# A change to a kernel

A Trainium2 kernel in raw Bass. Each change is traced through the code before it is run; then its result is given, and at the end why.

## The inputs

From the reference program:

~~~python
kernel_name = 'mk_adaln_d1_jaxref_r4_6be65d'
~~~

The reference program's inputs, by name, type and shape:

~~~text
L0_attn_x: float32 [2, 2048, 256]
L0_attn_Wq: float32 [256, 256]
L0_attn_Wk: float32 [256, 256]
L0_attn_Wv: float32 [256, 256]
L0_attn_Wo: float32 [256, 256]
L0_ffn_w1s: float32 [256, 1024]
L0_ffn_w2s: float32 [256, 1024]
L0_ffn_w3s: float32 [1024, 256]
L0_ffn_W1: float32 [8, 256, 1024]
L0_ffn_W2: float32 [8, 256, 1024]
L0_ffn_W3: float32 [8, 1024, 256]
L0_ffn_Wg: float32 [256, 8]
L0_c: float32 [2, 256]
L0_wmod: float32 [256, 1536]
~~~

## The kernel

This version passes the check below. Parts that the changes do not touch are left out, as marked.

~~~python
import concourse.bass as bass
from concourse import mybir
from contextlib import ExitStack
F32 = mybir.dt.float32
F32R = mybir.dt.float32r
BF16 = mybir.dt.bfloat16
F16 = mybir.dt.float16
I32 = mybir.dt.int32
U32 = mybir.dt.uint32
ALU = mybir.AluOpType
ACT = mybir.ActivationFunctionType
AX = mybir.AxisListType
ds = bass.ds
P = 128
B, S, D = 2, 2048, 256
T = B * S
KD = D // P
H, HD = 16, 16
F = 1024
KF = F // P
E = 8
CHUNKS = T // P
TILE = 256
SUB = TILE // P
STEPS = T // TILE
TILES_MAX = T // TILE + E
SORTED = (TILES_MAX + 1) * TILE
XROW = D + 2
EPS = 1e-5
MASKED = -1e30
RING = 3
LOADS = 9
# ... lines 33 to 39 stand in the diff
    def __call__(self, ins):
        ins.then_inc(self.sem, 1)
        self.n += 1
    def wait(self):
        self.eng.wait_ge(self.sem, self.passed + self.n)
    def step(self, ins):
        self(ins)
        self.wait()
class Tensors:
    def __init__(self, nc, stack):
        self.nc, self.stack = nc, stack
    def sb(self, name, shape, dtype=F32):
        return self.stack.enter_context(self.nc.sbuf_tensor(name, shape, dtype))
    def ps(self, name, shape):
# ... lines 54 to 69 stand in the diff
def setup(nc, g, dram):
    with ExitStack() as stack:
        t = Tensors(nc, stack)
        cond = t.sb("cond", [P, KD, B])
        cond_e = t.sb("cond_e", [P, KD, B])
        cond_silu = t.sb("cond_silu", [P, KD, B])
        cond_wide, wmod = g.cond_wide, g.wmod
        wqkv = t.sb("wqkv", [P, KD, 3 * D])
        zeros = g.zeros
        number = t.sb("number", [P, CHUNKS], I32)
        col_ps = t.ps("col_ps", [P, 512])
        cond_in, wmod_in, wq_in = (t.sem(n) for n in ("cond_in", "wmod_in", "wq_in"))
        act_done, col_done = (t.sem(n) for n in ("s_act_done", "s_col_done"))
        silu_done, dve_own, pool_own, zeroed = (
            t.sem(n) for n in ("silu_done", "s_dve_own", "s_pool_own", "zeroed"))
        pad_out = g.pad_out
        with nc.Block() as block:
            @block.sync
            def _(sp):
# ... lines 89 to 102 left out
                sp.dma_start(dram["v"][0:P, :].rearrange("p (a b) -> p a b", a=2),
                             zeros[:, 0:2, 0:H * VROW // 4].rearrange("p a b -> p a b").bitcast(BF16)
                             ).then_inc(pad_out, 16)
                sp.wait_ge(cond_in, 16)
            @block.gpsimd
            def _(pool):
                order = OwnOrder(pool, pool_own)
                order.step(nc.gpsimd.memset(zeros[:], 0.0))
                order.step(nc.gpsimd.iota(number[:, 0:SUB], pattern=[[P, SUB]], base=T, channel_multiplier=1))
                order.step(nc.gpsimd.tensor_copy(zeros[:, :, D], number[:, 0:SUB]))
                pool.sem_inc(zeroed, 1)
                order.step(nc.gpsimd.iota(number[:], pattern=[[P, CHUNKS]], base=0, channel_multiplier=1))
                order(nc.gpsimd.tensor_copy(g.x[:, :, D], number[:]))
                for b in range(B):
                    order(nc.gpsimd.memset(g.x[:, b * CHUNKS // B:(b + 1) * CHUNKS // B, D + 1:XROW], float(b)))
                order(nc.gpsimd.memset(g.ident[:], 0.0))
# ... lines 119 to 124 stand in the diff
                    pattern=[[-1, P]], channel_multiplier=1))
                order(nc.gpsimd.tensor_copy(g.identb[:], g.ident[:]))
                for m in range(2):
                    for head in range(2):
                        prev = g.mask[:, m, head * 256:head * 256 + P]
                        own = g.mask[:, m, head * 256 + P:head * 256 + 2 * P]
                        if m == 0:
                            order(nc.gpsimd.memset(prev, MASKED))
                        else:
                            order(nc.gpsimd.affine_select(
                                out=prev, in_=prev, compare_op=ALU.is_gt, fill=MASKED, base=0,
                                pattern=[[1, P]], channel_multiplier=-1))
                        order(nc.gpsimd.affine_select(
                            out=own, in_=own, compare_op=ALU.is_ge, fill=MASKED, base=0,
                            pattern=[[-1, P]], channel_multiplier=1))
                order.wait()
# ... lines 141 to 149 left out
            def _(dve):
                order = OwnOrder(dve, dve_own)
                dve.wait_ge(act_done, 1)
                order.step(nc.vector.tensor_scalar(cond_e[:], cond_e[:], 1.0, None, ALU.add))
                order.step(nc.vector.reciprocal(cond_e[:], cond_e[:]))
                order.step(nc.vector.tensor_tensor(cond_silu[:], cond[:], cond_e[:], ALU.mult))
# ... lines 156 to 160 left out
                order(nc.vector.tensor_scalar(g.scale_a[:], cols[:, 1].rearrange("p m b -> p b m"),
                                              1.0, None, ALU.add))
                dve.wait_ge(act_done, 3)
                order(nc.vector.scalar_tensor_tensor(
                    g.wqkv_lo[:, :, 0:D], wqkv[:, :, 0:D], HD ** -0.5, g.wqkv_hi[:, :, 0:D].bitcast(F32),
                    ALU.mult, ALU.subtract))
                order(nc.vector.tensor_tensor(g.wqkv_lo[:, :, D:3 * D], wqkv[:, :, D:3 * D],
                                              g.wqkv_hi[:, :, D:3 * D].bitcast(F32), ALU.subtract))
                order.wait()
            @block.tensor
            def _(pe):
                pe.wait_ge(silu_done, 1)
                pe.wait_ge(wmod_in, 16)
                for n in range(2 * KD):
                    for k in range(KD):
                        last = nc.tensor.matmul(col_ps[:, n * B:(n + 1) * B], wmod[:, k, n * P:(n + 1) * P],
                                                cond_silu[:, k, :], start=(k == 0), stop=(k == KD - 1))
                last.then_inc(col_done, 1)
def load_tokens(sp, g, dram, m, u):
    sp.dma_start(g.x[:, ds(m * SUB, SUB), 0:D],
                 dram["x"][ds(m * TILE, TILE), :].rearrange("(s p) d -> p s d", p=P)).then_inc(g.x_in[u], 16)
def project(nc, g, dram):
    with ExitStack() as stack:
        t = Tensors(nc, stack)
        xn = t.sb("xn", [P, 2, SUB, D])
        h_t = t.sb("h_t", [P, 2, KD, TILE])
        h_hi = t.sb("h_hi", [P, 2, KD, TILE], F32R)
        h_lo = t.sb("h_lo", [P, 2, KD, TILE], F32R)
        qk, v_rows, qk_out, v_out = g.qk, g.v_rows, g.qk_out, g.v_out
# ... lines 190 to 205 stand in the diff
        def steps(eng, body):
            with eng.Fori(0, STEPS // 2 - 2) as k:
                for u in range(2):
                    body(2 * k + u, u, k, None)
            for k in range(STEPS // 2 - 2, STEPS // 2):
                for u in range(2):
                    body(2 * k + u, u, k, 2 * k + u)
        def inside(n, ahead):
            return n is None or n + ahead < STEPS
        with nc.Block() as block:
            @block.sync
            def _(sp):
                for m in range(2, 4):
                    sp.wait_ge(x_in[m % 2], 16)
                    load_tokens(sp, g, dram, m, m % 2)
                def body(n, u, k, last):
                    if inside(last, 4):
# ... lines 223 to 230 left out
                    if last == STEPS - 2:
                        sp.wait_ge(g.pad_out, 32)
                        sp.wait_ge(qk_out[0], 16 * 2)
                        sp.wait_ge(v_out[0], 16 * 2)
                        load_chunk(sp, g, dram, 0, 0)
                steps(sp, body)
                sp.wait_ge(g.wo_in, 32)
            @block.gpsimd
            def _(pool):
                pool.sem_inc(s["qk_split"], 2)
                pool.sem_inc(s["v_rest_ready"], 2)
                pool.sem_inc(s["v_split"], 2)
                for u in range(2):
                    pool.sem_inc(qk_out[u], 16)
                    pool.sem_inc(v_out[u], 16)
                for u in range(2):
# ... lines 247 to 254 stand in the diff
                for m in range(3):
                    per = find_rstd(m, m % 2, m * per)
                def body(n, u, k, last):
                    if inside(last, 3):
                        find_rstd(n + 3, 1 - u, (n + 3) * per)
                    pool.wait_ge(s["v_1"], n + 1)
                    for c in range(SUB):
                        last_ins = nc.gpsimd.tensor_tensor(
                            v_rows[:, u, c, :, 2 * HD:3 * HD], v_rest[:, c].rearrange("p (h d) -> p h d", h=H),
                            v_rows[:, u, c, :, HD:2 * HD], ALU.subtract)
                    last_ins.then_inc(s["v_split"], 1)
                steps(pool, body)
            @block.scalar
            def _(act):
                def evacuate_h(m, u, batch):
                    act.wait_ge(s["h_transposed"], m + 1)
                    for kd in range(KD):
# ... lines 272 to 274 left out
                        last_ins = nc.scalar.activation(h_hi[:, u, kd], h_ps[:, kd], ACT.Identity, bias=sh, scale=sc)
                    last_ins.then_inc(s["hi_ready"], 1)
# ... lines 277 to 284 left out
                def body(n, u, k, last):
                    if inside(last, 1):
# ... lines 287 to 289 left out
                    for half in range(2):
                        last_ins = nc.scalar.activation(
                            qk[:, u, 0, 2 * half:2 * half + 2].rearrange("p m t -> p (m t)"),
                            qk_ps[:, u, half], ACT.Copy)
                    last_ins.then_inc(s["qk_hi"], 1)
                    act.wait_ge(s["v_done"], n + 1)
                    act.wait_ge(v_out[u], 16 * (k + 1))
                    nc.scalar.activation(v_rows[:, u, :, :, 0:HD], v_ps[:, u].rearrange("p c (h d) -> p c h d", h=H),
                                         ACT.Copy).then_inc(s["v_0"], 1)
                steps(act, body)
            @block.vector
            def _(dve):
                def take_stats(m, u, k, passed):
                    order = OwnOrder(dve, s["dve_own"], passed)
                    dve.wait_ge(x_in[u], 16 * (k + 1))
                    apart(nc, g)
                    for c in range(SUB):
                        order(nc.vector.bn_stats(stats[:, u, c], g.x[:, ds(m * SUB + c, 1), 0:D].rearrange("p a d -> p (a d)")))
# ... lines 308 to 320 stand in the diff
                    for c in range(SUB):
                        last_ins = nc.vector.tensor_scalar(
                            xn[:, u, c], g.x[:, ds(m * SUB + c, 1), 0:D].rearrange("p a d -> p (a d)"),
                            mean_var[:, u, c, 0:1], rstd[:, u, c:c + 1], ALU.subtract, ALU.mult)
                    last_ins.then_inc(s["xn_ready"], 1)
                def rest_of_h(m, u):
                    dve.wait_ge(s["hi_ready"], m + 1)
                    nc.vector.tensor_tensor(h_lo[:, u], h_t[:, u], h_hi[:, u].bitcast(F32),
                                            ALU.subtract).then_inc(s["lo_ready"], 1)
                per = take_stats(0, 0, 0, 0)
                take_stats(1, 1, 0, per)
                normalise(0, 0)
                take_stats(2, 0, 1, 2 * per)
                normalise(1, 1)
                rest_of_h(0, 0)
                def body(n, u, k, last):
                    if inside(last, 1):
                        rest_of_h(n + 1, 1 - u)
                    if inside(last, 2):
                        dve.wait_ge(s["h_transposed"], n + 1)
                        normalise(n + 2, u)
                    if inside(last, 3):
                        take_stats(n + 3, 1 - u, k + 1 + u, (n + 3) * per)
                    dve.wait_ge(s["qk_hi"], n + 1)
                    for half in range(2):
                        last_ins = nc.vector.tensor_tensor(
                            qk[:, u, 1, 2 * half:2 * half + 2].rearrange("p m t -> p (m t)"), qk_ps[:, u, half],
                            qk[:, u, 0, 2 * half:2 * half + 2].rearrange("p m t -> p (m t)").bitcast(F32), ALU.subtract)
                    last_ins.then_inc(s["qk_split"], 1)
                    dve.wait_ge(s["v_0"], n + 1)
                    dve.wait_ge(s["v_split"], n + 2)
                    nc.vector.tensor_tensor(
                        v_rest[:].rearrange("p c (h d) -> p c h d", h=H),
                        v_ps[:, u].rearrange("p c (h d) -> p c h d", h=H), v_rows[:, u, :, :, 0:HD],
                        ALU.subtract).then_inc(s["v_rest_ready"], 1)
# ... lines 356 to 360 left out
            def _(pe):
                def transpose_h(m, u):
                    pe.wait_ge(s["xn_ready"], m + 1)
                    for kd in range(KD):
                        for c in range(SUB):
                            last_ins = nc.tensor.transpose(h_ps[:, kd, c * P:(c + 1) * P],
                                                           xn[:, u, c, kd * P:(kd + 1) * P], g.ident[:])
                    last_ins.then_inc(s["h_transposed"], 1)
                pe.wait_ge(g.wmod_rest_in, 16)
                for b in range(B):
                    for half in range(2):
                        for k in range(KD):
                            last_ins = nc.tensor.matmul(
# ... lines 374 to 376 left out
                    last_ins.then_inc(s["rows_done"], 1)
                transpose_h(0, 0)
                pe.wait_ge(s["rows_used"], B)
                def body(n, u, k, last):
                    pe.wait_ge(s["lo_ready"], n + 1)
                    if inside(last, 1):
# ... lines 383 to 389 left out
                    for c in range(SUB):
                        cols = slice(c * P, (c + 1) * P)
                        last_ins = products(nc, v_ps[:, u, c],
# ... lines 393 to 395 left out
                    last_ins.then_inc(s["v_done"], 1)
                steps(pe, body)
def products(nc, out, operands, done):
    n = len(operands)
    for i, (l_hi, l_lo, r_hi, r_lo) in enumerate(operands):
        nc.tensor.matmul(out, l_lo, r_hi, start=(i == 0), stop=False)
        nc.tensor.matmul(out, l_hi, r_lo, start=False, stop=False)
        last = nc.tensor.matmul(out, l_hi, r_hi, start=False, stop=(i == n - 1))
    if done is not None:
        last.then_inc(done, 1)
    return last
# ... lines 407 to 412 left out
        sp.dma_start(g.k_stack[rows, r].bitcast(F32), k).then_inc(g.qkv_in[r], 16)
    sp.dma_start(g.v_win[:, r], dram["v"][ds(c * P, 2 * P), :].rearrange("(w p) n -> p w n", p=P)
                 ).then_inc(g.qkv_in[r], 16)
def attend(nc, g, dram):
    with ExitStack() as stack:
        t = Tensors(nc, stack)
        q_stack, k_stack, v_win, qkv_in = g.q_stack, g.k_stack, g.v_win, g.qkv_in
        sign, size = (g.raw[:, i * B * D:(i + 1) * B * D].rearrange("p (b d) -> p b d", b=B) for i in range(2))
        neg_max = t.sb("neg_max", [P, RING, 2])
        probs = t.sb("probs", [P, 2, 2, 2 * P])
        pt_hi = t.sb("pt_hi", [P, 2, 4, P], F16)
        pt_lo = t.sb("pt_lo", [P, 2, 4, P], F16)
        inverse = t.sb("inverse_sums", [P, 2, PAIRS])
        att_raw = t.sb("att_raw", [P, 2, PAIRS, HD])
        att = t.sb("att", [P, 2, PAIRS, HD])
        att_t = t.sb("att_t", [P, KD, P])
# ... lines 429 to 437 stand in the diff
        h_mul = t.sb("h_mul", [P, D])
        h = t.sb("h2", [P, RING, D])
        h_t = t.sb("h2_t", [P, KD, P])
        s_ps = t.ps("s_ps", [P, RING, 512])
        pt_ps = t.ps("pt_ps", [P, 2, 512])
        o_ps = t.ps("o_ps", [P, 2, 512])
        rows_ps = t.ps("rows_ps", [P, 512])
# ... lines 445 to 453 stand in the diff
                body(c, c % RING, c // RING)
            with eng.Fori(0, (CHUNKS - 5) // RING) as k:
                for v in range(RING):
                    body(2 + v + RING * k, (2 + v) % RING, k + (2 + v) // RING)
            for c in range(CHUNKS - 3, CHUNKS + 2):
                body(c, c % RING, c // RING)
        def within(c, back=0, ahead=0):
            return not isinstance(c, int) or back <= c < CHUNKS + back - ahead
        def flat(a):
            return a.rearrange("p a d -> p (a d)")
        with nc.Block() as block:
            @block.sync
            def _(sp):
                for c in range(1, RING):
                    for u in range(2):
                        stores = 2 if c < RING - 1 else STEPS // 2 + 1
# ... lines 470 to 476 left out
                def body(c, r, turn):
                    if within(c, back=2):
# ... lines 479 to 481 left out
                    if within(c, ahead=RING):
                        sp.wait_ge(s["pv_done"], PAIRS * (c + 1) + 2)
                        load_chunk(sp, g, dram, c + RING, r)
                    if isinstance(c, int) and c < 2:
                        pad("h_sorted", D, c)
                    if isinstance(c, int) and CHUNKS - 3 <= c < CHUNKS - 1:
                        pad("x_sorted", XROW, c - (CHUNKS - 3))
                    if isinstance(c, int) and c == CHUNKS - 1:
                        load_weights(sp, g, dram["w1s"], dram["w2s"], dram["w3s"], g.shared_in)
                chunks(body, sp)
                for r in range(RING):
                    sp.wait_ge(h_out[r], 16 * ((CHUNKS - 1 - r) // RING + 2))
                sp.wait_ge(zero_out, 16 * 2 * SUB)
            @block.gpsimd
            def _(pool):
                for name, n in (("p_transposed", 2), ("pv_done", 2), ("o_used", 2), ("att_transposed", 1),
                                ("logits_used", 2)):
# ... lines 499 to 505 stand in the diff
                        order = OwnOrder(pool, s["pool_own"], OWN * (c - 2) + ROOT)
                        slot, its_turn = (r + 1) % RING, turn - (r < 2)
                        batch = (c - 2) // (CHUNKS // B)
                        pool.wait_ge(s["xn_ready"], c - 1)
                        order.step(nc.gpsimd.tensor_tensor(h_mul[:], xn[:], flat(g.scale_b[:, ds(batch, 1), :]),
                                                           ALU.mult))
                        pool.wait_ge(h_out[slot], 16 * (its_turn + 1))
                        nc.gpsimd.tensor_tensor(h[:, slot], h_mul[:], flat(g.shift_b[:, ds(batch, 1), :]),
                                                ALU.add).then_inc(s["h_ready"], 1)
                    if within(c, back=1):
                        x = flat(g.x[:, ds(c - 1, 1), 0:D])
# ... lines 517 to 524 stand in the diff
                def exps(n, p, r):
                    act.wait_ge(s["max_ready"], n + 1)
                    act.wait_ge(s["p_transposed"], n + 1)
                    for i in range(2):
                        ins = nc.scalar.activation(probs[:, p % 2, i], s_ps[:, r, i * 2 * P:(i + 1) * 2 * P],
                                                   ACT.Exp, bias=neg_max[:, r, i:i + 1])
                    ins.then_inc(s["exp_done"], 1)
                exps(0, 0, 0)
                def body(c, r, turn):
                    for p in range(PAIRS):
                        n = PAIRS * c + p
                        if within(c, ahead=(p == PAIRS - 1)):
                            exps(n + 1, p + 1, (PAIRS * r + p + 1) % RING)
                        if p == 3 and within(c, back=1):
                            act.wait_ge(s["att_transposed"], c + 1)
                            nc.scalar.activation(att_t[:].rearrange("p k t -> p (k t)"), rows_ps[:, 0:D],
                                                 ACT.Copy).then_inc(s["att_t_ready"], 1)
                        if p == 6 and within(c, back=2):
                            act.wait_ge(s["h_transposed"], c - 1)
                            nc.scalar.activation(h_t[:].rearrange("p k t -> p (k t)"), rows_ps[:, 0:D],
                                                 ACT.Copy).then_inc(s["h_t_ready"], 1)
                        if within(c):
                            act.wait_ge(s["p_transposed"], n + 3)
                            act.wait_ge(s["pv_done"], n + 1)
                            nc.scalar.activation(pt_hi[:, p % 2].rearrange("p a t -> p (a t)"), pt_ps[:, p % 2],
                                                 ACT.Copy).then_inc(s["hi_done"], 1)
                chunks(body, act)
            @block.vector
            def _(dve):
# ... lines 554 to 557 left out
                def sum_parts(c, half):
                    dve.wait_ge(s["pv_done"], PAIRS * c + 4 * half + 4 + 2)
                    o = o_ps[:, half, 0:PAIRS * VROW].rearrange("p (h c) -> p h c", h=PAIRS)
                    nc.vector.tensor_reduce(
                        att_raw[:, half], o[:, :, 0:3 * HD].rearrange("p h (a d) -> p h d a", a=3), AX.X, ALU.add)
                    nc.vector.reciprocal(inverse[:, half], o[:, :, 3 * HD]).then_inc(s["o_used"], 1)
                def divide(c, half):
                    dve.wait_ge(s["o_used"], 2 * c + half + 1 + 2)
                    if half == 0:
                        dve.wait_ge(s["att_transposed"], c + 1)
                    nc.vector.tensor_tensor(
                        att[:, half], att_raw[:, half], inverse[:, half].unsqueeze(2).broadcast_to([P, PAIRS, HD]),
                        ALU.mult).then_inc(s["att_ready"], 1)
                def gate(c):
                    dve.wait_ge(s["projected"], c)
                    nc.vector.tensor_tensor(gated[:], rows_ps[:, D:2 * D],
                                            flat(g.gate_a[:, ds((c - 1) // (CHUNKS // B), 1), :]),
                                            ALU.mult).then_inc(s["gated_ready"], 1)
                def statistics(c):
                    dve.wait_ge(s["x_ready"], c)
# ... lines 578 to 591 stand in the diff
                                            ALU.subtract, ALU.mult).then_inc(s["xn_ready"], 1)
                def keep_logits(c):
                    dve.wait_ge(s["logits_done"], c - 1)
                    nc.vector.tensor_copy(flat(g.logits[:, ds(c - 2, 1), :]), rows_ps[:, D:D + E]
                                          ).then_inc(s["logits_used"], 1)
                order = OwnOrder(dve, gates_own)
                for gate_rows in (g.gate_a, g.gate_b):
                    order.step(nc.vector.tensor_scalar(sign[:], gate_rows[:], 0.0, 2.0, ALU.is_ge, ALU.mult))
                    order.step(nc.vector.tensor_scalar(sign[:], sign[:], 1.0, None, ALU.subtract))
                    order.step(nc.vector.tensor_tensor(size[:], gate_rows[:], sign[:], ALU.mult))
                    order.step(nc.vector.tensor_scalar(size[:], size[:], 0.25, None, ALU.max))
                    order.step(nc.vector.tensor_tensor(gate_rows[:], size[:], sign[:], ALU.mult))
                order(nc.vector.tensor_tensor(g.gate_step[:], g.gate_b[:, 1, :], g.gate_b[:, 0, :], ALU.subtract))
                row_max(0, 0)
                row_max(1, 1)
                def body(c, r, turn):
                    for p in range(PAIRS):
# ... lines 609 to 614 stand in the diff
                            divide(c - 1, 1)
                        if p == 2 and within(c, back=2):
# ... lines 617 to 637 stand in the diff
                def which_mask(c):
                    per = CHUNKS // B
                    which = (c + per - 1) // per - c // per
                    return which if isinstance(which, int) else pe.snap(pe.to_reg(which), min_val=0, max_val=1)
                def scores(n, p, r, turn, mask, guard=True):
                    bank = (PAIRS * r + p) % RING
                    if p == 0:
                        pe.wait_ge(qkv_in[r], 16 * LOADS * (turn + 1))
                    if guard:
                        pe.wait_ge(s["exp_done"], n - 2)
                    nc.tensor.matmul(s_ps[:, bank], g.identb[:], flat(g.mask[:, ds(mask, 1), :]),
                                     start=True, stop=False)
                    for i in range(2):
                        ins = nc.tensor.matmul(s_ps[:, bank, i * 2 * P:(i + 1) * 2 * P], q_stack[:, r, 2 * p + i],
                                               k_stack[:, r, 2 * p + i], start=False, stop=(i == 1))
                    ins.then_inc(s["scored"], 1)
                def transpose_probs(n, p):
                    pe.wait_ge(s["exp_done"], n + 1)
                    for i in range(2):
                        for w in range(2):
                            ins = nc.tensor.transpose(pt_ps[:, p % 2, (2 * i + w) * P:(2 * i + w + 1) * P],
                                                      probs[:, p % 2, i, w * P:(w + 1) * P], g.ident[:])
                    ins.then_inc(s["p_transposed"], 1)
                def weigh(c, n, p, r):
                    pe.wait_ge(s["lo_done"], n + 1)
# ... lines 663 to 665 left out
                    for i in range(2):
                        head = 2 * p + i
                        col = (head % PAIRS) * VROW
                        for w in range(2):
                            for part, pt in enumerate((pt_lo, pt_hi)):
# ... lines 671 to 689 left out
                def body(c, r, turn):
                    mask = which_mask(c) if within(c) else None
                    for p in range(PAIRS):
                        n = PAIRS * c + p
                        q = p + RING
                        if p == 4 and within(c, back=1):
                            pe.wait_ge(s["att_t_ready"], c)
                            multiply_rows(att_t, g.wo, D, "projected")
                        if p == 7 and within(c, back=2):
                            pe.wait_ge(s["h_t_ready"], c - 1)
                            multiply_rows(h_t, g.wg, E, "logits_done")
                        if q < PAIRS:
                            if within(c):
                                scores(n + RING, q, r, turn, mask)
                        elif within(c, ahead=1):
# ... lines 705 to 707 left out
                        if within(c, ahead=(p == PAIRS - 1)):
                            transpose_probs(n + 1, p + 1)
                        if p == 2 and within(c, back=1):
                            pe.wait_ge(s["att_ready"], 2 * c)
                            pe.wait_ge(s["logits_used"], c)
                            transpose_rows(att[:].rearrange("p a h d -> p (a h d)"), "att_transposed")
                        if p == 5 and within(c, back=2):
                            pe.wait_ge(s["h_ready"], c - 1)
                            if within(c, back=1):
                                pe.wait_ge(s["gated_ready"], c)
                            transpose_rows(h[:, (r + 1) % RING], "h_transposed")
                        if within(c):
                            weigh(c, n, p, r)
                chunks(body, pe)
def route(nc, g, dram):
    with ExitStack() as stack:
# ... lines 724 to 730 left out
        whole = t.sb("whole", [P, E], I32)
# ... lines 732 to 736 left out
        hi_done, lo_done, eight_ready, chosen, ranked, own = (
            t.sem("r_" + n) for n in ("hi_done", "lo_done", "eight_ready", "chosen", "ranked", "own"))
        with nc.Block() as block:
# ... lines 740 to 743 left out
            def _(act):
                for i in range(3):
                    act.wait_ge(g.shared_in, 48)
                    cols = slice(i * KD * F, (i + 1) * KD * F)
                    nc.scalar.activation(g.w_hi[:, 0, cols], g.raw[:, cols], ACT.Copy).then_inc(hi_done, 1)
            @block.gpsimd
            def _(pool):
                for e in range(E):
                    nc.gpsimd.memset(less_eight[:, e:e + 1], float(e - E))
# ... lines 753 to 758 left out
                for i in range(1, 3):
                    pool.wait_ge(hi_done, i + 1)
                    cols = slice(i * KD * F, (i + 1) * KD * F)
                    nc.gpsimd.tensor_tensor(g.w_lo[:, 0, cols], g.raw[:, cols], g.w_hi[:, 0, cols].bitcast(F32),
                                            ALU.subtract).then_inc(lo_done, 1)
                pool.wait_ge(lo_done, 2)
            @block.vector
            def _(dve):
                order = OwnOrder(dve, own)
# ... lines 768 to 773 left out
                order.step(nc.vector.tensor_tensor(held[:], onehot[:], experts, ALU.mult))
# ... lines 775 to 777 left out
                dve.wait_ge(hi_done, 1)
                order(nc.vector.tensor_tensor(g.w_lo[:, 0, 0:KD * F], g.raw[:, 0:KD * F],
                                              g.w_hi[:, 0, 0:KD * F].bitcast(F32), ALU.subtract))
# ... lines 781 to 785 left out
                while d < CHUNKS:
                    order(nc.vector.tensor_tensor(sums[:, 1 - now, d:], sums[:, now, d:], sums[:, now, :CHUNKS - d],
                                                  ALU.add))
                    order.step(nc.vector.tensor_copy(sums[:, 1 - now, :d], sums[:, now, :d]))
                    now, d = 1 - now, 2 * d
                order.step(nc.vector.tensor_scalar(tiles[:], sums[:, now, CHUNKS - 1], float(TILE - 1), None, ALU.add))
                order.step(nc.vector.tensor_copy(whole[:], tiles[:]))
                order.step(nc.vector.tensor_scalar(whole[:], whole[:], TILE.bit_length() - 1, None,
                                                   ALU.logical_shift_right))
# ... lines 795 to 798 left out
                while d < E:
                    order(nc.vector.tensor_tensor(tile_sums[:, 1 - at, d:], tile_sums[:, at, d:],
                                                  tile_sums[:, at, :E - d], ALU.add))
                    order.step(nc.vector.tensor_copy(tile_sums[:, 1 - at, :d], tile_sums[:, at, :d]))
                    at, d = 1 - at, 2 * d
                order(nc.vector.memset(bounds[:, 0:1], float(STEPS)))
                order(nc.vector.tensor_scalar(bounds[:, 1:], tile_sums[:, at], float(STEPS), None, ALU.add))
                order.step(nc.vector.tensor_tensor(tiles[:], tile_sums[:, at], tiles[:], ALU.subtract))
                order(nc.vector.tensor_copy(g.bounds[:], bounds[:]))
                order(nc.vector.tensor_scalar(tiles[:], tiles[:], float(TILE), None, ALU.mult))
                order.step(nc.vector.tensor_tensor(sums[:, now], sums[:, now], counts[:], ALU.subtract))
                order.step(nc.vector.tensor_tensor(sums[:, now], sums[:, now],
                                                   rank_ps[:, 0:CHUNKS * E].rearrange("p (c e) -> p c e", e=E), ALU.add))
                order.step(nc.vector.tensor_tensor(sums[:, now], sums[:, now],
                                                   tiles[:].unsqueeze(1).broadcast_to(wide), ALU.add))
                order.step(nc.vector.tensor_tensor(sums[:, now], sums[:, now], onehot[:], ALU.mult))
                order.step(nc.vector.tensor_reduce(top[:], sums[:, now], AX.X, ALU.add))
# ... lines 816 to 833 left out
def experts(nc, g, dram):
    with ExitStack() as stack:
# ... lines 836 to 851 left out
        names = ("scattered", "index_h_ready", "index_x_ready", "h_transposed", "h_hi_ready", "h_ready", "gu_done", "gelu_done",
                 "mul_done", "a_hi_done", "a_ready", "y_done", "x_ready", "y_used", "x_rows_out", "x_rows_free", "x_in", "gates_ready", "raw_in",
# ... lines 854 to 856 left out
        def tiles(eng, body, before=None):
# ... lines 858 to 878 left out
        with nc.Block() as block:
            @block.sync
            def _(sp):
                def body(i, slot, nxt, routed, last):
                    snap = (lambda v: v) if isinstance(i, int) else (lambda v: sp.snap(sp.to_reg(v)))
                    scattered = snap(SUB * 16 * (i + 1))
                    at = snap((i + 1 - STEPS if routed or last else i + 1) * TILE)
                    x_at = snap((i - STEPS) * TILE)
                    sp.wait_ge(s["h_transposed"], i + 1)
                    if not routed:
                        sp.wait_ge(s["scattered"], scattered)
                    load_rows(sp, g, dram, "h_sorted" if routed or last else "h_rows", at)
# ... lines 891 to 901 left out
            def _(pool):
# ... lines 903 to 907 left out
                def apart_on_pool(cell):
                    return nc.gpsimd.tensor_tensor(g.scrap[:, cell:cell + 1], g.scrap[:, 1:2], g.scrap[:, 1:2], ALU.add)
# ... lines 910 to 924 left out
                def body(i, slot, nxt, routed, last):
                    if not routed and not last:
                        scatter_h(i + 1)
                    if nxt is not None:
                        for p in range(PIECES):
                            pool.wait_ge(s["hi_split"], PIECES * nxt + p + 1)
                            cols = slice(p * PIECE, (p + 1) * PIECE)
                            ins = nc.gpsimd.tensor_tensor(g.w_lo[:, 1 - slot, cols], g.raw[:, cols],
                                                          g.w_hi[:, 1 - slot, cols].bitcast(F32), ALU.subtract)
# ... lines 934 to 936 left out
                    pool.wait_ge(s["x_ready"], i + 1)
# ... lines 938 to 955 left out
            def _(act):
                def evacuate_h(i):
                    act.wait_ge(s["h_transposed"], i + 1)
                    nc.scalar.activation(h_hi[:], h_ps[:], ACT.Copy).then_inc(s["h_hi_ready"], 1)
                def body(i, slot, nxt, routed, last):
# ... lines 961 to 974 left out
            def _(dve):
                def rest_of_h(i):
                    dve.wait_ge(s["h_hi_ready"], i + 1)
                    nc.vector.tensor_tensor(h_lo[:], h_ps[:], h_hi[:].bitcast(F32), ALU.subtract).then_inc(s["h_ready"], 1)
                def body(i, slot, nxt, routed, last):
                    def low(j):
                        dve.wait_ge(s["a_hi_done"], KF * i + j + 1)
                        nc.vector.tensor_tensor(a_lo[:, j], a[:, j % 3], a_hi[:, j].bitcast(F32),
                                                ALU.subtract).then_inc(s["a_ready"], 1)
                    for j in range(KF):
                        dve.wait_ge(s["gelu_done"], KF * i + j + 1)
                        nc.vector.tensor_tensor(a[:, j % 3], gelu[:, j % 2], gu_ps[:, j % 4, TILE:2 * TILE],
                                                ALU.mult).then_inc(s["mul_done"], 1)
# ... lines 988 to 993 left out
                    if routed:
                        dve.wait_ge(s["x_in"], 16 * (i + 1))
                        for c in range(SUB):
                            ins = nc.vector.scalar_tensor_tensor(
                                gates[:, c], g.gate_step[:], x_rows[:, c, D + 1:XROW], g.gate_b[:, 0, :],
                                ALU.mult, ALU.add)
# ... lines 1000 to 1006 left out
                    for c in range(SUB):
                        ins = nc.vector.tensor_tensor(gated[:, c, 0:D], y_ps[:, c, 0:D], gate(c), ALU.mult)
# ... lines 1009 to 1013 left out
                    nc.vector.tensor_tensor(x_rows[:, :, 0:n], x[:, :, 0:n], gated[:, :, 0:n],
                                            ALU.add).then_inc(s["x_ready"], 1)
# ... lines 1016 to 1020 left out
            def _(pe):
                def transpose_h(i):
# ... lines 1023 to 1027 left out
                    ins.then_inc(s["h_transposed"], 1)
# ... lines 1029 to 1032 left out
                def body(i, slot, nxt, routed, last):
# ... lines 1034 to 1040 left out
                                     [(*weights(slot, which, kd, cols, F), h_hi[:, kd], h_lo[:, kd])
                                      for kd in range(KD)], s["gu_done"] if which else None)
                    transpose_h(i + 1)
                    pe.wait_ge(s["y_used"], i + 1)
                    for k in range(KF):
                        pe.wait_ge(s["a_ready"], KF * i + k + 1)
                        w_hi, w_lo = weights(slot, 2, k, slice(0, D), D)
                        for c in range(SUB):
                            cols = slice(c * P, (c + 1) * P)
                            out = y_ps[:, c, 0:D]
                            nc.tensor.matmul(out, a_lo[:, k, cols], w_hi, start=(k == 0), stop=False)
                            nc.tensor.matmul(out, a_hi[:, k, cols], w_lo, start=False, stop=False)
                            ins = nc.tensor.matmul(out, a_hi[:, k, cols], w_hi, start=False, stop=(k == KF - 1))
                    ins.then_inc(s["y_done"], 1)
                transpose_h(0)
                tiles(pe, body, lambda e: pe.wait_ge(s["lo_split"], e + 1))
class Globals:
# ... lines 1058 to 1064 stand in the diff
        self.gate_b = t.sb("gate_b", [P, B, D])
        self.raw = t.sb("w_raw", [P, 3 * KD * F])
        self.shared_in = t.sem("shared_in")
        self.gate_step = t.sb("gate_step", [P, D])
    def for_attention(self, t):
        self.identb = t.sb("identb", [P, P], BF16)
        self.mask = t.sb("mask", [P, 2, 512], BF16)
        self.zeros = t.sb("zeros", [P, SUB, XROW])
        self.wmod = self.raw[:, 0:KD * 6 * D].rearrange("p (k n) -> p k n", k=KD)
        self.cond_wide = self.raw[:, KD * 6 * D:KD * (6 * D + B * P)].rearrange("p (k b n) -> p k b n", k=KD, b=B)
        self.x_in = [t.sem(f"x_in{u}") for u in range(2)]
        self.wmod_rest_in, self.wo_in, self.pad_out = (t.sem(n) for n in ("wmod_rest_in", "wo_in", "pad_out"))
        self.qk = t.sb("qk_hilo", [P, 2, 2, 4, TILE], F32R)
        self.v_rows = t.sb("v_rows", [P, 2, SUB, H, VROW], BF16)
        self.qk_out = [t.sem(f"qk_out{u}") for u in range(2)]
        self.v_out = [t.sem(f"v_out{u}") for u in range(2)]
# ... lines 1081 to 1093 left out
    def for_experts(self, t):
        self.slots = t.sb("slots", [P, CHUNKS], U32)
        self.bounds = t.sb("bounds", [P, E + 1], I32)
# ... lines 1097 to 1100 left out
        self.before = t.sb("before", [P, P])
# ... lines 1102 to 1141 left out
~~~

## The check

Each version is built for the chip and then run in the instruction-level simulator with its race detector on. The run must end, and the outputs must be finite and agree with the reference within bounds. A version can fail by a data race, a semaphore race, a deadlock, NaN or inf, wrong values, a read of memory that it has not written, or a refusal by the build. The simulator fills memory that was never written with NaN and refuses most reads of bytes that still belong to an earlier tile.

## Change 1, to the kernel above

~~~diff
--- before.py
+++ after.py
@@ -33,7 +33,7 @@
 VROW = 50
 VCOLS = 3 * HD + 1
 PAIRS = H // 2
-RSQRT_MAGIC = 0x5F3759DF + 1
+RSQRT_MAGIC = float(0x5F3759DF)
 class OwnOrder:
     def __init__(self, eng, sem, passed=0):
         self.eng, self.sem, self.passed, self.n = eng, sem, passed, 0
@@ -54,16 +54,16 @@
         return self.stack.enter_context(self.nc.psum_tensor(name, shape, F32))
     def sem(self, name):
         return self.stack.enter_context(self.nc.semaphore(name))
-def rsqrt(nc, order, y, guess, v, t, g):
+def rsqrt(nc, order, y, variance, v, t, g):
     n = y.shape[-1]
-    order.step(nc.gpsimd.tensor_tensor(y.bitcast(I32), guess, g.magic[:, 0:n], ALU.add))
-    for i in range(3):
+    order.step(nc.gpsimd.tensor_tensor(v, variance, g.eps[:, 0:n], ALU.add))
+    order(nc.gpsimd.tensor_tensor(y, v, g.minus_half[:, 0:n], ALU.pow))
+    order.step(nc.gpsimd.tensor_tensor(v, v, g.minus_half[:, 0:n], ALU.mult))
+    for i in range(1):
         order.step(nc.gpsimd.tensor_tensor(t, y, y, ALU.mult))
         order.step(nc.gpsimd.tensor_tensor(t, t, v, ALU.mult))
         order.step(nc.gpsimd.tensor_tensor(t, t, g.three_halves[:, 0:n], ALU.add))
         last = nc.gpsimd.tensor_tensor(y, y, t, ALU.mult)
-        if i < 2:
-            order.step(last)
     return last
 def apart(nc, g):
     nc.vector.tensor_copy(g.scrap[:, 0:1], g.scrap[:, 1:2])
@@ -119,6 +119,8 @@
                 order(nc.gpsimd.memset(g.mask[:], 0.0))
                 order(nc.gpsimd.memset(g.magic[:], RSQRT_MAGIC))
                 order(nc.gpsimd.memset(g.scrap[:], 0.0))
+                order(nc.gpsimd.memset(g.eps[:], EPS))
+                order(nc.gpsimd.memset(g.minus_half[:], -0.5))
                 order.step(nc.gpsimd.memset(g.three_halves[:], 1.5))
                 order.step(nc.gpsimd.affine_select(
                     out=g.ident[:], in_=g.ident[:], compare_op=ALU.not_equal, fill=1.0, base=0,
@@ -190,16 +192,14 @@
         v_rest = t.sb("v_rest", [P, SUB, D])
         stats = t.sb("stats", [P, 2, SUB, 6])
         mean_var = t.sb("mean_var", [P, 2, SUB, 2])
-        var = t.sb("var", [P, 2, SUB])
-        minus_half_var = t.sb("minus_half_var", [P, 2, SUB])
-        guess = t.sb("guess", [P, 2, SUB], I32)
+        newv = t.sb("newv", [P, 2, SUB])
         rstd = t.sb("rstd", [P, 2, SUB])
         newt = t.sb("newt", [P, 2, SUB])
         h_ps = t.ps("h_ps", [P, KD, TILE])
         qk_ps = t.ps("qk_ps", [P, 2, 2, 512])
         v_ps = t.ps("v_ps", [P, 2, SUB, D])
         x_in = g.x_in
-        names = ("guess_ready", "rstd_ready", "xn_ready", "h_transposed", "hi_ready", "lo_ready",
+        names = ("var_ready", "rstd_ready", "xn_ready", "h_transposed", "hi_ready", "lo_ready",
                  "qk_done", "v_done", "qk_hi", "qk_split", "v_0", "v_1", "v_rest_ready", "v_split", "rows_done", "rows_used", "dve_own",
                  "pool_own")
         s = {n: t.sem("p_" + n) for n in names}
@@ -247,8 +247,8 @@
                     nc.gpsimd.memset(v_rows[:, u, :, :, 3 * HD:VROW], 1.0)
                 def find_rstd(m, u, passed):
                     order = OwnOrder(pool, s["pool_own"], passed)
-                    pool.wait_ge(s["guess_ready"], m + 1)
-                    rsqrt(nc, order, rstd[:, u], guess[:, u], minus_half_var[:, u], newt[:, u],
+                    pool.wait_ge(s["var_ready"], m + 1)
+                    rsqrt(nc, order, rstd[:, u], mean_var[:, u, :, 1], newv[:, u], newt[:, u],
                           g).then_inc(s["rstd_ready"], 1)
                     return order.n
                 per = 0
@@ -308,13 +308,8 @@
                     order.wait()
                     apart(nc, g)
                     for c in range(SUB):
-                        order(nc.vector.bn_aggr(mean_var[:, u, c], stats[:, u, c]))
-                    order.wait()
-                    order(nc.vector.tensor_scalar(minus_half_var[:, u], mean_var[:, u, :, 1], EPS, -0.5,
-                                                  ALU.add, ALU.mult))
-                    order.step(nc.vector.tensor_scalar(var[:, u], mean_var[:, u, :, 1], EPS, None, ALU.add))
-                    nc.vector.tensor_scalar(guess[:, u], var[:, u].bitcast(I32), 1, -1, ALU.logical_shift_right,
-                                            ALU.bitwise_xor).then_inc(s["guess_ready"], 1)
+                        last_ins = nc.vector.bn_aggr(mean_var[:, u, c], stats[:, u, c])
+                    last_ins.then_inc(s["var_ready"], 1)
                     return order.n
                 def normalise(m, u):
                     dve.wait_ge(s["rstd_ready"], m + 1)
@@ -429,9 +424,7 @@
         gated = t.sb("gated", [P, D])
         stats = t.sb("stats2", [P, 6])
         mean_var = t.sb("mean_var2", [P, 2])
-        var = t.sb("var2", [P, 1])
-        minus_half_var = t.sb("minus_half_var2", [P, 1])
-        guess = t.sb("guess2", [P, 1], I32)
+        newv = t.sb("newv2", [P, 1])
         rstd = t.sb("rstd2", [P, 1])
         newt = t.sb("newt2", [P, 1])
         xn = t.sb("xn2", [P, D])
@@ -445,9 +438,9 @@
         h_out = [t.sem(f"h_out{r}") for r in range(RING)]
         zero_out, gates_own = t.sem("zero_out"), t.sem("gates_own")
         names = ("scored", "max_ready", "exp_done", "p_transposed", "hi_done", "lo_done", "pv_done", "o_used",
-                 "att_ready", "att_transposed", "att_t_ready", "projected", "gated_ready", "x_ready", "guess_ready",
+                 "att_ready", "att_transposed", "att_t_ready", "projected", "gated_ready", "x_ready", "var_ready",
                  "rstd_ready", "xn_ready", "h_ready", "h_transposed", "h_t_ready", "logits_done",
-                 "logits_used", "stats_ready", "dve_own", "pool_own")
+                 "logits_used", "stats_ready", "pool_own")
         s = {n: t.sem("a_" + n) for n in names}
         def chunks(body, eng):
             for c in range(2):
@@ -499,7 +492,7 @@
                     pool.sem_inc(s[name], n)
                 for r in range(RING):
                     pool.sem_inc(h_out[r], 16)
-                ROOT = 12
+                ROOT = 6
                 OWN = ROOT + 1
                 def body(c, r, turn):
                     if within(c, back=2):
@@ -517,8 +510,8 @@
                         pool.wait_ge(s["gated_ready"], c)
                         nc.gpsimd.tensor_tensor(x, x, gated[:], ALU.add).then_inc(s["x_ready"], 1)
                         order = OwnOrder(pool, s["pool_own"], OWN * (c - 1))
-                        pool.wait_ge(s["guess_ready"], c)
-                        rsqrt(nc, order, rstd[:], guess[:], minus_half_var[:], newt[:], g).then_inc(s["rstd_ready"], 1)
+                        pool.wait_ge(s["var_ready"], c)
+                        rsqrt(nc, order, rstd[:], mean_var[:, 1:2], newv[:], newt[:], g).then_inc(s["rstd_ready"], 1)
                 chunks(body, pool)
             @block.scalar
             def _(act):
@@ -578,14 +571,9 @@
                     apart(nc, g)
                     nc.vector.bn_stats(stats[:], flat(g.x[:, ds(c - 1, 1), 0:D])).then_inc(s["stats_ready"], 1)
                 def variance(c):
-                    order = OwnOrder(dve, s["dve_own"], 3 * (c - 1))
                     dve.wait_ge(s["stats_ready"], c)
                     apart(nc, g)
-                    order.step(nc.vector.bn_aggr(mean_var[:], stats[:]))
-                    order(nc.vector.tensor_scalar(minus_half_var[:], mean_var[:, 1:2], EPS, -0.5, ALU.add, ALU.mult))
-                    order.step(nc.vector.tensor_scalar(var[:], mean_var[:, 1:2], EPS, None, ALU.add))
-                    nc.vector.tensor_scalar(guess[:], var[:].bitcast(I32), 1, -1, ALU.logical_shift_right,
-                                            ALU.bitwise_xor).then_inc(s["guess_ready"], 1)
+                    nc.vector.bn_aggr(mean_var[:], stats[:]).then_inc(s["var_ready"], 1)
                 def normalise(c):
                     dve.wait_ge(s["rstd_ready"], c - 1)
                     nc.vector.tensor_scalar(xn[:], flat(g.x[:, ds(c - 2, 1), 0:D]), mean_var[:, 0:1], rstd[:, 0:1],
@@ -609,6 +597,11 @@
                         n = PAIRS * c + p
                         if within(c, ahead=(p >= PAIRS - 2)):
                             row_max(n + 2, (PAIRS * r + p + 2) % RING)
+                        if within(c):
+                            dve.wait_ge(s["hi_done"], n + 1)
+                            nc.vector.tensor_tensor(pt_lo[:, p % 2].rearrange("p a t -> p (a t)"), pt_ps[:, p % 2],
+                                                    pt_hi[:, p % 2].rearrange("p a t -> p (a t)"),
+                                                    ALU.subtract).then_inc(s["lo_done"], 1)
                         if p == 0 and within(c, back=1):
                             sum_parts(c - 1, 1)
                         if p == 1 and within(c, back=1):
@@ -617,21 +610,16 @@
                             normalise(c)
                         if p == 4 and within(c, back=1):
                             gate(c)
-                        if p == 5 and within(c):
+                        if p == 5 and within(c, back=1):
+                            statistics(c)
+                        if p == 6 and within(c):
                             sum_parts(c, 0)
-                        if p == 6 and within(c):
+                        if p == 6 and within(c, back=1):
+                            variance(c)
+                        if p == 7 and within(c):
                             divide(c, 0)
-                        if p == 6 and within(c, back=1):
-                            statistics(c)
-                        if p == 7 and within(c, back=1):
-                            variance(c)
                         if p == 7 and within(c, back=2):
                             keep_logits(c)
-                        if within(c):
-                            dve.wait_ge(s["hi_done"], n + 1)
-                            nc.vector.tensor_tensor(pt_lo[:, p % 2].rearrange("p a t -> p (a t)"), pt_ps[:, p % 2],
-                                                    pt_hi[:, p % 2].rearrange("p a t -> p (a t)"),
-                                                    ALU.subtract).then_inc(s["lo_done"], 1)
                 chunks(body, dve)
             @block.tensor
             def _(pe):
@@ -1058,7 +1046,9 @@
     def __init__(self, t):
         self.x = t.sb("x_res", [P, CHUNKS, XROW])
         self.ident = t.sb("ident", [P, P])
-        self.magic = t.sb("magic", [P, SUB], I32)
+        self.magic = t.sb("magic", [P, SUB])
+        self.eps = t.sb("eps", [P, SUB])
+        self.minus_half = t.sb("minus_half", [P, SUB])
         self.three_halves = t.sb("three_halves", [P, SUB])
         self.logits = t.sb("logits", [P, CHUNKS, E])
         self.scrap = t.sb("scrap", [P, 8])
~~~

### Trace

1. The diff, hunk by hunk.
- `RSQRT_MAGIC` becomes a float, and `g.magic` (last hunk) becomes F32.
- `rsqrt` takes the variance, adds `g.eps`, uses `ALU.pow` with `g.minus_half`, and runs one Newton trip instead of three.
- Setup adds memsets of `g.eps` and `g.minus_half`, both `[P, SUB]`.
- `project` drops `var`, `minus_half_var` and `guess`, adds `newv`, and renames `guess_ready` to `var_ready`. `take_stats` ends on `bn_aggr`.
- `attend` makes the same swap and drops `dve_own`. `ROOT` goes from 12 to 6.
- The attend DVE body moves the `pt_lo` subtraction (bank `pt_ps[p % 2]`) ahead of the side work, and moves `statistics`, `sum_parts(c, 0)`, `variance` and `divide(c, 0)` to p = 5, 6, 6, 7.

2. Magic. The only printed reader was the old first line of `rsqrt`, now gone. The F32 memset writes bytes that nothing printed reads, so the value is inert.

3. New constants. `order(nc.gpsimd.memset(g.eps[:], EPS))` and the `minus_half` memset precede `order.step(nc.gpsimd.memset(g.three_halves[:], 1.5))`, whose wait covers every count issued so far. The first read is in `project`, after setup's Pool has passed `order.wait()`. Slices: `n` is 2 for `rstd[:, u]` and 1 for `rstd[:]`; both fit `[P, SUB]`. They are written before they are read.

4. `rsqrt` arithmetic. v = var + eps; y = v^-0.5; v = -0.5(var + eps); t = y·y·v + 1.5 = 1; y·t. This is a correct Newton step on an already good root. Variance is non-negative, so the base is at least 1e-5 and no NaN arises. All operands are F32 SBUF, which GpSimd can reach; `mean_var[:, u, :, 1]` steps 8 bytes and has shape `[P, 2]`, matching eps. Is `pow` a legal two-tensor op on GpSimd? The Trainium skill does not say; it describes these as software loops on the Q7 cores. No printed line refuses it, so a small risk stays.

5. Order inside `rsqrt`. Counts: v add is 1 (waited); pow is 2 (no wait); v mult is 3 (waited at passed + 3, so pow has landed too); the three t steps are 4, 5, 6; the last is returned uncounted. Does the mult overwrite `v` while pow reads it? Both cover the same partitions and elements. The Trainium skill's GPSIMD page says core k owns its 16 partitions and starts instruction N+1 as soon as it finishes its share of N. The reader of a partition is therefore the core that later writes it, after finishing. The hazard is write-after-read in one in-order core, and the data read by the mult was waited for at count 1.

6. `ROOT = 6`, `OWN = 7`. At c = 1, passed 0, ends at 6. At c = 2 the `h_mul` step starts from 7·0 + 6 = 6, ends at 7; then `OWN * (c - 1)` = 7, ends at 13. At c = 3: 7 + 6 = 13, then 14, then 20. At c = 33 only the `h_mul` part runs, from 7·31 + 6 = 223. That equals 7·31 + 6 after c = 32. In `project`, `find_rstd` returns 6; passed values are 0, 6, 12, then (n + 3)·6. The counts agree.

7. `take_stats`. `order.n` is now 2 (two `bn_stats`), with passed 0, 2, 4, (n + 3)·2. The aggregates no longer touch `dve_own`; the second increments `var_ready`, and VectorE's queue is strict FIFO. Removed waits: does `normalise` read `mean_var` stale? It waits `rstd_ready` ≥ m + 1, which Pool raises after `var_ready` ≥ m + 1, so the aggregate has completed. Does `bn_aggr` for m + 2 overwrite variance Pool still reads? `take_stats(2, 0)` follows `normalise(0, 0)`, which waited for Pool's final instruction of m = 0. In the middle, `take_stats(n + 3, 1 - u)` follows the previous trip's `normalise(n + 1, 1 - u)`. `rstd[:, u]` is rewritten only after `var_ready` m + 3, issued behind `normalise(m, u)` and behind an `order.wait()` on later work. Closed by that chain.

8. Attend's `variance(c)`. Its stats were completed via `stats_ready` ≥ c. Rewriting `mean_var` at p = 6 comes after `normalise(c)` at p = 2, which waited `rstd_ready` ≥ c - 1; that also proves Pool's read of the old variance and the old `bn_aggr` done, protecting `stats` at p = 5. `newv` is private to Pool and all its reads are stepped. `rstd` is rewritten after `var_ready` c, queued behind `normalise(c)`; the DVE's `stats_ready` wait sits between.

9. Moved `pt_lo`: can it deadlock? It waits `hi_done` ≥ n + 1. ACT needs `p_transposed` n + 3 (transpose n, issued in PE trip n - 1) and `pv_done` n + 1 (weigh n - 2), plus `exps(n + 1)`, whose `row_max(n + 1)` was DVE trip n - 1.
- p = 3: ACT first waits `att_transposed` ≥ c + 1; PE's p = 2 needs `att_ready` 2c, given by `divide(c - 1, 1)` at DVE p = 1. Met.
- p = 4: `gate` needs `projected`, at the head of PE p = 4, which needs weigh 3, thus `pt_lo` 3. Met.
- p = 5: `statistics` waits `x_ready` c; Pool needs `xn_ready` (p = 2), an older `h_out`, and `gated_ready` (p = 4). Met.
- p = 6: ACT waits `h_transposed` from PE p = 5, needing `h_ready` and `gated_ready`. Met. `sum_parts(c, 0)` waits pv 8c + 6, weigh 3. Met.
- p = 7: `keep_logits` waits PE p = 7, which needs `h_t_ready` from ACT p = 6 and weigh 6 from `pt_lo` 6. Met.
- p = 0: `sum_parts(c - 1, 1)` after `pt_lo` needs only the previous chunk's weighs.

10. Counters and banks after the move. `o_used` is still half 0 then half 1: 2c + 3 after `sum_parts(c, 0)`, exactly `divide(c, 0)`'s wait, and 2c + 4 after `sum_parts(c, 1)`. `att[:, 0]` is rewritten only after `att_transposed` c + 1. `pt_ps` is read after ACT's `hi_done`, and PE rewrites that bank only beyond a weigh that waited `lo_done`. `rows_ps` accesses keep `gated_ready` and `logits_used`. PE's wait on `o_used` is in left-out lines; its counter order is unchanged.

11. End trips. At c = 32, `within(c)` is false, so `pt_lo` and `sum_parts(c, 0)` stop while `gate`, `statistics` and `variance` run with `back=1`; at c = 33 only `normalise` and `keep_logits` remain. Pool's matching waits have the same ranges.

12. Weighing. No certain fault was found. The riskiest new accesses are the unwaited overwrite of `v` behind `pow` and the unproven `pow` on GpSimd. A pass is forecast, the residue being a refusal or a strict race report.

Verdict before the run: it passes the check (chance of passing: 80 in 100).

### Result

The version failed with a data race.

~~~text
RaceCondition: Single-core race (core 0)
WRITE(scrap) without proper synchronization with prior op WRITE(scrap) which is DVE instruction #12, but this WRITE is only synchronized with DVE instructions through #11.
Prior Instruction I-579 : DVE TensorCopy wait:S[p_dve_own]>=2 out=[dt.float32@scrap_set:[[8, 128], [1, 1]]] in=[dt.float32@scrap_set+1:[[8, 128], [1, 1]]] 
Current Instruction I-583 : DVE TensorCopy wait:S[x_in1]>=16 out=[dt.float32@scrap_set:[[8, 128], [1, 1]]] in=[dt.float32@scrap_set+1:[[8, 128], [1, 1]]] 
~~~

## Trying a fix

Both copies in the message are `apart(nc, g)` calls writing `scrap` column 0. I-579, DVE instruction #12, follows `p_dve_own` >= 2, so it is the second call in `take_stats(0, 0, 0, 0)`. I-583 follows `x_in1` >= 16, so it opens `take_stats(1, 1, 0, per)`. The wait for two `bn_stats` reaches #11 only. Change 1 removed the `order.wait()` and `order.step` behind `bn_aggr`, which covered #12; queue order does not replace them. `take_stats(2, 0, 1, 2 * per)` has the same gap, since `normalise(0, 0)` proves only the first tile's aggregates. In the loop, and in attend, `normalise` waits for the latest aggregate through `rstd_ready`. A repair needs DVE to wait for the last `bn_aggr`; `var_ready` already counts it, so one wait in `take_stats` covers every call without changing a count.

~~~diff
--- before.py
+++ after.py
@@ -311,4 +311,5 @@
                         last_ins = nc.vector.bn_aggr(mean_var[:, u, c], stats[:, u, c])
                     last_ins.then_inc(s["var_ready"], 1)
+                    dve.wait_ge(s["var_ready"], m + 1)
                     return order.n
                 def normalise(m, u):
~~~

Tile m raises `var_ready` to m + 1, so the new wait proves both aggregates and the `scrap` copy before them finished ahead of the next `apart`. It waits only for earlier DVE work, so it adds no cycle, and `dve_own` keeps its two counts per tile. What remains is what the first fault may have hidden: the unwaited overwrite of `v` behind `pow`, the values from `pow`, and the moved work in attend. Chance of passing: 77 in 100.

The patched version passed the check.

The run confirms that one DVE wait on `var_ready` orders the two `scrap` writes, and it shows no second fault; the patched version was not run on a chip. The wait is needed only behind the first two startup calls. Elsewhere `normalise` already supplies it, so in the loop DVE can no longer issue its `qk` remainder before `bn_aggr` ends, with no printed need. A wait at those two calls alone would be narrower. Nor does a repair need the last `bn_aggr`, as the try says: any wait that covers the second `scrap` copy would do. By the printed lines the patch changes no value that is read; it makes an order that the check asks for.

## Why change 1 failed

The checker takes two VectorE writes to the same bytes as ordered only when a wait or an explicit drain between them covers the first; queue order does not count. Before the change, the waits on `bn_aggr` and `var` supplied that as a side effect.

On a chip nothing printed would be harmed: both copies write `scrap[:, 1:2]`, set by one memset, and no printed line reads cell 0. Only the checker objects.

The trace in hindsight. Step 7 went wrong. It noted "The aggregates no longer touch `dve_own`; the second increments `var_ready`, and VectorE's queue is strict FIFO", asked "Removed waits", and then tested only `mean_var`, `rstd` and `normalise`. It never listed `g.scrap`, which the unchanged `apart(nc, g)` lines write, and no other step visited it.

Two printed lines would have shown it: `per = take_stats(0, 0, 0, 0)` and `take_stats(1, 1, 0, per)`, with no `normalise` between.

Step 12 carried the gap on: it ranked the overwrite of `v` behind `pow` as the riskiest access. In step 8, "all its reads are stepped" is inexact: `pow` reads `newv` under a bare `order`, and the wait of the multiply behind it covers that read.

Steps 5 and 6 hold in count, and the patched version keeps that `rsqrt`.

To carry over. When a change moves an instruction's increment from the engine's own awaited semaphore to one only another engine awaits, list every buffer that engine wrote or read up to it, scratch cells of spacer copies included, and find the wait or explicit drain before that engine's next rewrite of each, and before its next read of each that it wrote, startup trips first. TensorE's accumulating matmuls from one row tile are apart from this: `products` issues them into one `out` with no wait between them.
